# A change to a kernel

A Trainium2 kernel in raw Bass. Each change is traced through the code before it is run; then its result is given, and at the end why.

## The inputs

From the reference program:

~~~python
kernel_name = 'mk_conv_attn_hybrid_d2_conv_nchw128_r4_58730a'
~~~

The reference program's inputs, by name, type and shape:

~~~text
x: float32 [8, 32, 16, 16]
L0_conv_w_dw: float32 [16, 1, 5, 5]
L0_conv_ln_w: float32 [16]
L0_conv_w_off: float32 [3, 16]
L0_conv_wq: float32 [32, 32]
L0_conv_wk: float32 [32, 32]
L0_conv_wv: float32 [32, 32]
L0_conv_wo: float32 [32, 32]
L0_conv_rpe: float32 [4, 31, 31]
L1_ffn_gate_w: float32 [16, 32]
L1_ffn_gate_b: float32 [16]
L1_ffn_weight1: float32 [16, 33, 128]
L1_ffn_weight2: float32 [16, 129, 32]
~~~

## The kernel

This version passes the check below. Parts that the changes do not touch are left out, as marked.

~~~python
from contextlib import ExitStack
import numpy as np
import concourse.bass as bass
from concourse import mybir
F32 = mybir.dt.float32
BF16 = mybir.dt.bfloat16
U32 = mybir.dt.uint32
ALU = mybir.AluOpType
ACT = mybir.ActivationFunctionType
AX = mybir.AxisListType
P = 128
B, C = 8, 32
IMG = 16
M = IMG * IMG
NHALF = M // P
G = 2
GC = C // G
HG = 2
DH = C // (G * HG)
KS, STRIDE, PAD = 5, 4, 2
PADIMG = IMG + 2 * PAD
NK = IMG // STRIDE
N = NK * NK
RPE = 2 * IMG - 1
RPAD = RPE + 1
MAXSHIFT = 4
WIN = IMG + 1 + MAXSHIFT
NE, HID = 16, 128
E4 = P // C
EQ = NE // E4
TOPK = 8
NT = 2
B4 = B // NT
EPS = 1e-5
BUSY = {
    "xn_ready": 45, "off_ready": 22, "off_blk_ready": 28, "w_smp_ready": 20, "xs_ready": 8,
    "d_prob_ready": 12, "prob_copied": 3, "t1_ready": 20, "t1_copied": 7, "t2_ready": 12,
    "picked_ready": 16, "pooled_ready": 9, "hidden_ready": 3, "out2_ready": 15,
}
QK_SCALE = float(DH) ** -0.5
OFFSET = 1.0 / NK * 0.5 * (IMG - 1)
SCORE_BOUND = float(C)
TAKEN = -3e38
SHUT = 2.0 ** 40
def columns(*widths):
    places, at = {}, 0
    for name, width in widths:
        places[name] = (at, at + width)
        at += width
    return places, at
CONST_COLS, NCONST = columns(
    ("same_b", B), ("eps", 1), ("bound", 1), ("head", HG), ("ref_x", 1), ("at_row", 4), ("at_pixel", 3),
    ("points", 2 * N),
    ("ident", P), ("center", P), ("avg", P),
    ("same_b4", NT * B), ("minus_b4", B4), ("row_b", B), ("row_slot", E4), ("frac_x", IMG), ("steps", MAXSHIFT),
    ("shut", P), ("center_c", P))
CONST_CUTS = (0, CONST_COLS["ident"][0], CONST_COLS["same_b4"][0], CONST_COLS["shut"][0], NCONST)
WEIGHT_COLS, NWEIGHT = columns(
    ("wq", G * C), ("dw", KS * KS), ("ln_w", 1), ("w_off", 3), ("wkvo", 3 * G * C), ("rpe", G * HG * RPAD),
    ("gate_w", NE), ("gate_b", 1), ("bias1", NE), ("bias2", C))
WEIGHT_CUT = WEIGHT_COLS["wkvo"][0]
def table_columns():
    half = 0.5 * (IMG - 1)
    at = half * ((0.5 / IMG * 2 - 1) - ((np.arange(NK) + 0.5) / NK * 2 - 1)) + IMG - 1
    least = np.floor(at - OFFSET).astype(int)
    assert (np.floor(at + OFFSET) - least).max() <= MAXSHIFT
    return least.tolist(), at - least
def shape_constants():
    c = np.zeros((P, NCONST), np.float32)
    def put(name, a):
        lo, hi = CONST_COLS[name]
        c[:, lo:hi] = np.broadcast_to(np.asarray(a, np.float64).reshape(len(a), -1), (P, hi - lo))
    p = np.arange(P)
    avg = (p[:, None] // GC == p[None, :] // GC) / GC
    put("avg", avg)
# ... lines 76 to 84 left out
    ref_y, ref_x = np.repeat(ref, NK), np.tile(ref, NK)
# ... lines 86 to 99 left out
def build(nc, x_in, consts_in, weights_in, w1_in, w2_in, out):
    with ExitStack() as ctx:
        def sb(name, shape, dt=F32):
            return ctx.enter_context(nc.sbuf_tensor(name, shape, dt))
        def sem(name):
            return ctx.enter_context(nc.semaphore(name))
        ps = ctx.enter_context(nc.psum_tensor("ps", [P, 8 * 512], F32))
        def bank(n, cols=512):
            return ps[:, 512 * n:512 * n + cols]
# ... lines 109 to 113 left out
        def const(name):
            lo, hi = CONST_COLS[name]
            return cst[:, lo:hi]
        def weight(name):
            lo, hi = WEIGHT_COLS[name]
            return wts[:, lo:hi]
# ... lines 120 to 142 left out
        off_blk = sb("off_blk", [P, G, B, N])
        warm = sb("warm", [P, 8])
        zeros = sb("zeros", [P, P], BF16)
        th = sb("th", [P, 2, G * B * N])
        half_tanh = sb("half_tanh", [P, G * B * N])
# ... lines 148 to 152 left out
        w_smp = sb("w_smp", [P, NHALF, G * B * N])
        xs = sb("xs", [P, G, B * N])
        kv = sb("kv", [P, 2, G, NT, HG, B4 * N])
        vo = sb("vo", [P, G, NT, B4 * C])
        back_to_n = sb("back_to_n", [P, P])
        txh = sb("txh", [P, G])
        tx = sb("tx", [P, G])
        over = sb("over", [P, G, MAXSHIFT])
        odd_over = sb("odd_over", [P, G])
        odd = sb("odd", [P, G])
        pairs = sb("pairs", [P, G, MAXSHIFT // 2])
        whole = sb("whole", [P, G])
        frac = sb("frac", [P, G])
        dist = sb("dist", [P, G, IMG])
        tap_next = sb("tap_next", [P, G, IMG])
        tap_prev = sb("tap_prev", [P, G, IMG])
        tap_both = sb("tap_both", [P, G, IMG])
        tap_here = sb("tap_here", [P, G, IMG])
        win = sb("win", [P, IMG * HG, IMG + 1])
        here = sb("here", [P, G, HG, IMG, IMG])
        left = sb("left", [P, G, HG, IMG, IMG])
        right = sb("right", [P, G, HG, IMG, IMG])
        d_max = sb("d_max", [P, NHALF, 32])
        d_sub = sb("d_sub", [P, NHALF, 32, N])
        d_exp = sb("d_exp", [P, NHALF, 32, N])
        d_sum = sb("d_sum", [P, NHALF, 32])
        d_rec = sb("d_rec", [P, NHALF, 32])
        d_prob = sb("d_prob", [P, NHALF, 32, N])
        prob_t = sb("prob_t", [P, NHALF, G, NT, P])
        x_nat = sb("x_nat", [P, NT, M])
        wo_sum = sb("wo_sum", [P, G])
        wo_c = sb("wo_c", [P, G, C])
        woblk_c = sb("woblk_c", [P, G, B, C])
        vo_c = sb("vo_c", [P, G, NT, B4 * C])
        x2 = sb("x2", [P, NHALF, B, C])
        ln_c = sb("ln_c", [P, 2, NHALF, B, C])
        ln_sq = sb("ln_sq", [P, NHALF, B, C + 1])
        ln_ss = sb("ln_ss", [P, 2, NHALF, B])
        ln_std = sb("ln_std", [P, 2, NHALF, B])
        ln_rstd = sb("ln_rstd", [P, 2, NHALF, B])
        c_scaled = sb("c_scaled", [P, NHALF, B, C])
        u_sq = sb("u_sq", [P, NHALF, B, C + 1])
        t1 = sb("t1", [P, NHALF, B, C])
        t1_t = sb("t1_t", [P, NT, M])
        e_tok = sb("e_tok", [P, B, NHALF, M])
        e_sum = sb("e_sum", [P, B, NHALF])
        e_rec = sb("e_rec", [P, B, NHALF])
        ot = sb("ot", [P, NT, M])
        o_n = sb("o_n", [P, NHALF, B, C])
        t2 = sb("t2", [P, NHALF, B, C])
        t2_t = sb("t2_t", [P, NT, M])
        logits = sb("logits", [P, M])
        g_low = sb("g_low", [P, 1])
        g_exp = sb("g_exp", [P, M])
        g_sum = sb("g_sum", [P, 1])
        g_rec = sb("g_rec", [P, 1])
        chosen = sb("chosen", [P, M])
        top = sb("top", [P, TOPK])
        rest = sb("rest", [P, M])
        picked = sb("picked", [P, M])
        picked_t = sb("picked_t", [P, NHALF, P])
        pooled = sb("pooled", [P, EQ, E4, B])
        hidden = sb("hidden", [P, NE, B])
        own = sb("own", [P, E4, C])
        out2 = sb("out2", [P, C])
        out2_blk = sb("out2_blk", [P, B, C])
        y_sb = sb("y_sb", [P, NT, M])
        xnt_ps = bank(0).rearrange("p (h g c) -> p h g c", h=NHALF, g=G)
        off_ps = [bank(n, G * B * N) for n in (0, 1, 4)]
        row_ps = [ps[:, 1024 * g:1024 * g + 1024].rearrange("p (r c) -> p r c", c=RPAD) for g in range(G)]
        pt_ps = ps[:, 0:1024].rearrange("p (h g t m) -> p h g t m", h=NHALF, g=G, t=NT)
        t1t_ps = [bank(t, M) for t in range(NT)]
        ot_ps = [bank(t, M) for t in range(NT)]
        y_ps = [bank(t, M) for t in range(NT)]
        qpad_ps = [bank(2 + g, PADIMG * PADIMG).rearrange("p (y x) -> p y x", y=PADIMG) for g in range(G)]
        q_ps = [qpad_ps[g][:, PAD:PAD + IMG, PAD:PAD + IMG] for g in range(G)]
        att_ps = [bank(2 + h, B * C) for h in range(NHALF)]
# ... lines 230 to 244 left out
        s_banks = [(2, 3), (6, 7), (2, 3), (4, 5)]
        first_banks = [(2, 3), (4, 5)]
        def banks(pair, cols):
            return ps[:, 512 * pair[0]:512 * pair[0] + 1024].rearrange("p (b q) -> p b q", b=2)[:, :, 0:cols]
        x_loaded = [sem(f"x_loaded{g}") for g in range(G)]
        const_loaded = [sem(f"const_loaded{n}") for n in range(4)]
        weights_loaded = [sem(f"weights_loaded{n}") for n in range(2)]
        w1_loaded, w2_loaded = sem("w1_loaded"), sem("w2_loaded")
        stored = sem("stored")
        dve_step, pool_step, act_step = sem("dve_step"), sem("pool_step"), sem("act_step")
        gn_var_ready, gn_std_ready, xn_ready = sem("gn_var_ready"), sem("gn_std_ready"), sem("xn_ready")
        wq_ready, wkvo_ready, gate_blk_ready = sem("wq_ready"), sem("wkvo_ready"), sem("gate_blk_ready")
        back_to_n_ready = sem("back_to_n_ready")
        rpe_blk_ready, qpad_zeroed = sem("rpe_blk_ready"), sem("qpad_zeroed")
        pooled_zeroed, zeros_set = sem("pooled_zeroed"), sem("zeros_set")
        q_done, q_copied = sem("q_done"), sem("q_copied")
        xn_turned, xn_tok_copied, x_nat_loaded = sem("xn_turned"), sem("xn_tok_copied"), sem("x_nat_loaded")
        wo_c_ready, eps_set = sem("wo_c_ready"), sem("eps_set")
        off_ready = sem("off_ready")
        centered, squared, var_done = sem("centered"), sem("squared"), sem("var_done")
        off_std_ready, off_n_ready = sem("off_std_ready"), sem("off_n_ready")
        off_blk_ready, off_done = sem("off_blk_ready"), sem("off_done")
        tanh_ready, txh_ready, half_tanh_ready = sem("tanh_ready"), sem("txh_ready"), sem("half_tanh_ready")
        points_ready, a_rel_ready = sem("points_ready"), sem("a_rel_ready")
        a_smp_ready = sem("a_smp_ready")
        w_smp_ready = sem("w_smp_ready")
        hat_rel_ready, masks_ready, taps_ready = sem("hat_rel_ready"), sem("masks_ready"), sem("taps_ready")
        sampled, xs_ready = sem("sampled"), sem("xs_ready")
        k_done, v_done, k_ready, v_ready = sem("k_done"), sem("v_done"), sem("k_ready"), sem("v_ready")
        vo_done, vo_copied = sem("vo_done"), sem("vo_copied")
        rows_done, win_copied = sem("rows_done"), sem("win_copied")
        shifts_done, left_edge_zeroed = sem("shifts_done"), sem("left_edge_zeroed")
        hat_smp_ready = sem("hat_smp_ready")
        part_ready = [sem(f"part_ready{g}") for g in range(G)]
        logits_done, d_sub_ready = sem("logits_done"), sem("d_sub_ready")
        d_exp_ready, d_rec_ready = sem("d_exp_ready"), sem("d_rec_ready")
        d_prob_ready = [sem(f"d_prob_ready{h}") for h in range(NHALF)]
        prob_turned, prob_copied, att_done = sem("prob_turned"), sem("prob_copied"), sem("att_done")
        ln_c_ready, ln_sq_ready, ln_ss_ready, ln_std_ready = (
            sem("ln_c_ready"), sem("ln_sq_ready"), sem("ln_ss_ready"), sem("ln_std_ready"))
        t1_ready, t1_turned = sem("t1_ready"), sem("t1_turned")
        t1_copied = [sem(f"t1_copied{t}") for t in range(NT)]
        scores_done, exp_ready, e_sum_ready = sem("scores_done"), sem("exp_ready"), sem("e_sum_ready")
        c_scaled_ready, e_rec_ready = sem("c_scaled_ready"), sem("e_rec_ready")
        ot_done, ot_copied, o_turned, x2_ready = sem("ot_done"), sem("ot_copied"), sem("o_turned"), sem("x2_ready")
        t2_ready, t2_turned, g_done = sem("t2_ready"), sem("t2_turned"), sem("g_done")
        t2_copied = [sem(f"t2_copied{t}") for t in range(NT)]
        logits_copied, g_low_ready, g_exp_ready = sem("logits_copied"), sem("g_low_ready"), sem("g_exp_ready")
        picked_ready, picked_turned, picked_copied = sem("picked_ready"), sem("picked_turned"), sem("picked_copied")
        pooled_done, pooled_ready, hidden_done = sem("pooled_done"), sem("pooled_ready"), sem("hidden_done")
        hidden_ready = sem("hidden_ready")
        out2_done, out2_ready = sem("out2_done"), sem("out2_ready")
        y_done, y_ready = sem("y_done"), sem("y_ready")
        def conv_view(g, i):
            rows = qpad_ps[g][:, STRIDE * i:STRIDE * i + KS, :]
            return bass.AP(tensor=rows.tensor, offset=rows.offset,
                           ap=[list(rows.ap[0]), [STRIDE, NK], [PADIMG, KS], [1, KS]])
        block = ctx.enter_context(nc.Block())
        def tap(engine, product, g, window, shift, weights, x0=0):
            return engine.tensor_tensor(
                product[:, g, :, :, x0:], window[:, :, x0 + shift:IMG + shift].rearrange("p (y h) x -> p h y x", h=HG),
                weights[:, g, x0:].unsqueeze(1).unsqueeze(1).to_broadcast([P, HG, IMG, IMG - x0]), ALU.mult)
        def by_denominator(engine, h):
            return engine.tensor_tensor(d_prob[:, h], d_exp[:, h], d_rec[:, h].unsqueeze(2).to_broadcast([P, 32, N]),
                                        ALU.mult)
        def scale_by_sum(engine, t):
            batches = slice(B4 * t, B4 * t + B4)
            return engine.tensor_tensor(
                c_scaled[:, :, batches], ln_c[:, 0, :, batches],
                e_sum[:, batches].rearrange("p b h -> p h b").unsqueeze(3).to_broadcast([P, NHALF, B4, C]), ALU.mult)
        @block.sync
        def _(sp):
            def load_const(n):
                cols = slice(CONST_CUTS[n], CONST_CUTS[n + 1])
                sp.dma_start(cst[:, cols], consts_in[:, cols]).then_inc(const_loaded[n], 16)
            sp.dma_start(x_sb[:, 0, :], x_in[0]).then_inc(x_loaded[0], 16)
            load_const(0)
            load_const(1)
# ... lines 323 to 334 left out
        def _(pool):
            steps = [0]
            def link(ins):
                steps[0] += 1
                ins.then_inc(pool_step, 1)
                pool.wait_ge(pool_step, steps[0])
# ... lines 341 to 343 left out
            def blocks(dst, src, n_groups, width):
                return nc.gpsimd.tensor_tensor(
                    dst, src.unsqueeze(2).to_broadcast([P, n_groups, B, width]),
                    same_b.unsqueeze(1).unsqueeze(3).to_broadcast([P, n_groups, B, width]), ALU.mult)
# ... lines 348 to 379 left out
            link(nc.gpsimd.tensor_tensor(whole[:, :], pairs[:, :, 0], pairs[:, :, 1], ALU.add))
            link(nc.gpsimd.tensor_tensor(frac[:, :], tx[:, :], whole[:, :], ALU.subtract))
            link(nc.gpsimd.tensor_tensor(dist[:, :, :], frac[:, :].unsqueeze(2).to_broadcast([P, G, IMG]),
                                         const("frac_x").unsqueeze(1).to_broadcast([P, G, IMG]), ALU.subtract))
            nc.gpsimd.tensor_scalar(tap_next[:, :, :], dist[:, :, :], 0.0, None, ALU.max)
            link(nc.gpsimd.tensor_scalar(tap_prev[:, :, :], dist[:, :, :], -1.0, 0.0, ALU.mult, ALU.max))
            pool.wait_ge(hat_smp_ready, 1)
            for h in range(NHALF):
                nc.gpsimd.tensor_tensor(w_smp[:, h], hat_smp[:, h], hat_smp[:, 2], ALU.mult).then_inc(w_smp_ready, 1)
            link(nc.gpsimd.tensor_tensor(tap_both[:, :, :], tap_next[:, :, :], tap_prev[:, :, :], ALU.add))
            nc.gpsimd.tensor_scalar(tap_here[:, :, :], tap_both[:, :, :], -1.0, 1.0, ALU.mult,
                                    ALU.add).then_inc(taps_ready, 1)
            pool.wait_ge(win_copied, 1)
            pool.wait_ge(taps_ready, 1)
            tap(nc.gpsimd, left, 0, win, -1, tap_prev, 1).then_inc(part_ready[0], 1)
            tap(nc.gpsimd, right, 0, win, 1, tap_next).then_inc(part_ready[0], 1)
            tap(nc.gpsimd, here, 0, win, 0, tap_here).then_inc(part_ready[0], 1)
            pool.wait_ge(wo_c_ready, 1)
            for g in range(G):
                blocks(woblk_c[:, g].unsqueeze(1), wo_c[:, g].unsqueeze(1), 1, C).then_inc(wkvo_ready, 1)
            pool.wait_ge(d_rec_ready, 1)
            by_denominator(nc.gpsimd, 0).then_inc(d_prob_ready[0], 1)
            pool.wait_ge(ln_c_ready, NHALF)
            pool.wait_ge(e_sum_ready, NHALF + 1)
            scale_by_sum(nc.gpsimd, 0).then_inc(c_scaled_ready, 1)
            pool.wait_ge(e_rec_ready, 1)
            for h in range(NHALF):
                last = nc.gpsimd.tensor_tensor(
                    o_n[:, h], ln_c[:, 1, h],
                    e_rec[:, :, h].unsqueeze(2).to_broadcast([P, B, C]), ALU.mult)
            link(last)
            for h in range(NHALF):
                nc.gpsimd.tensor_tensor(x2[:, h], o_n[:, h], ln_c[:, 0, h], ALU.subtract).then_inc(x2_ready, 1)
        @block.scalar
        def _(act):
            act.dma_start(x_sb[:, 1, :], x_in[1]).then_inc(x_loaded[1], 16)
            act.dma_start(wts[:, 0:WEIGHT_CUT], weights_in[:, 0:WEIGHT_CUT]).then_inc(weights_loaded[0], 16)
            warmed = [0]
            def load_table(func):
                n = warmed[0]
                warmed[0] += 1
                nc.scalar.activation(warm[:, n:n + 1], zeros[:, 0:1], func)
            act.wait_ge(zeros_set, 1)
            load_table(ACT.Sqrt)
            act.dma_start(w2_sb[:, :, :], w2_in[:, 0:HID, :].rearrange("e h o -> h e o")).then_inc(w2_loaded, 16)
            act.wait_ge(const_loaded[0], 16)
            act.wait_ge(gn_var_ready, 1)
            nc.scalar.activation(gn_std[:, :], meanvar[:, :, 1], ACT.Sqrt, bias=const("eps")).then_inc(gn_std_ready, 1)
            def copy_q(g):
                act.wait_ge(off_ready, g + 1)
                nc.scalar.activation(q_sb[:, g].rearrange("p (y x) -> p y x", y=IMG), q_ps[g],
                                     ACT.Copy).then_inc(q_copied, 1)
            act.wait_ge(xn_turned, 1)
            nc.scalar.activation(xn_tok[:, :, :, :], xnt_ps, ACT.Copy, scale=0.5).then_inc(xn_tok_copied, 1)
            copy_q(0)
            act.wait_ge(centered, 1)
            nc.scalar.activation(off_sq[:, :], cen_ps, ACT.Square).then_inc(squared, 1)
            act.wait_ge(var_done, 1)
            nc.scalar.activation(off_std[:, :], var_ps, ACT.Sqrt, bias=const("eps")).then_inc(off_std_ready, 1)
            load_table(ACT.Gelu)
            act.wait_ge(off_n_ready, 1)
            nc.scalar.activation(off_blk[:, :, :, :], off_nblk[:, :, :, :], ACT.Gelu).then_inc(off_blk_ready, 1)
            copy_q(1)
            for j in range(2):
                act.wait_ge(off_done, j + 1)
                nc.scalar.activation(th[:, j], off_ps[j], ACT.Tanh).then_inc(tanh_ready, 1)
            act.wait_ge(off_done, 3)
            nc.scalar.activation(txh[:, :], tx_ps, ACT.Tanh).then_inc(txh_ready, 1)
            def distance(a, k, axis, place):
                act.wait_ge(points_ready, axis + 1)
                return nc.scalar.activation(a[:, k], points[:, axis], ACT.Abs, bias=const(place)[:, k:k + 1],
                                            scale=-1.0)
            for k in range(4):
                distance(a_rel, k, 0, "at_row").then_inc(a_rel_ready, 1)
            for k in range(3):
                distance(a_smp, k, 0 if k < NHALF else 1, "at_pixel").then_inc(a_smp_ready, 1)
            act.wait_ge(a_smp_ready, 3)
            nc.scalar.activation(hat_smp[:, :, :], a_smp[:, :, :], ACT.Relu, bias=1.0, scale=-1.0).then_inc(
                hat_smp_ready, 1)
            act.wait_ge(off_done, 4)
            nc.scalar.activation(half_tanh[:, :], off_ps[2], ACT.Tanh, scale=0.5).then_inc(half_tanh_ready, 1)
            load_table(ACT.Exp)
            act.wait_ge(shifts_done, 1)
            nc.scalar.activation(win[:, :, :], row_ps[0][:, :, 0:IMG + 1], ACT.Copy).then_inc(win_copied, 1)
            def copy_heads(w, ready):
                for hh in range(HG):
                    nc.scalar.activation(kv[:, w, :, :, hh], kv_ps[w].rearrange("p g (t j) -> p g t j", t=NT), ACT.Copy,
                                         scale=const("head")[:, hh:hh + 1]).then_inc(ready, 1)
            act.wait_ge(k_done, 1)
            copy_heads(0, k_ready)
            act.wait_ge(d_sub_ready, 1)
            nc.scalar.activation(d_exp[:, 0], d_sub[:, 0], ACT.Exp).then_inc(d_exp_ready, 1)
            act.wait_ge(v_done, 1)
            copy_heads(1, v_ready)
            act.wait_ge(d_sub_ready, 2)
            nc.scalar.activation(d_exp[:, 1], d_sub[:, 1], ACT.Exp).then_inc(d_exp_ready, 1)
            load_table(ACT.Sqrt)
            act.wait_ge(vo_done, 1)
            nc.scalar.activation(vo_c[:, :, :, :], voc_ps, ACT.Copy).then_inc(vo_copied, 1)
            for h in range(NHALF):
                act.wait_ge(prob_turned, h + 1)
                nc.scalar.activation(prob_t[:, h], pt_ps[:, h], ACT.Copy).then_inc(prob_copied, 1)
            act.wait_ge(vo_done, 2)
            nc.scalar.activation(vo[:, :, :, :], vo_ps, ACT.Copy).then_inc(vo_copied, 1)
            for h in range(NHALF):
                act.wait_ge(att_done, h + 1)
                centred = att_ps[h].rearrange("p (b c) -> p b c", b=B)
                nc.scalar.activation(ln_sq[:, h, :, 0:C], centred, ACT.Square,
                                     scale=float(C) ** -0.5).then_inc(ln_sq_ready, 1)
                nc.scalar.activation(ln_c[:, 0, h], centred, ACT.Copy).then_inc(ln_c_ready, 1)
            for h in range(NHALF):
                act.wait_ge(ln_ss_ready, h + 1)
                nc.scalar.activation(ln_std[:, 0, h], ln_ss[:, 0, h], ACT.Sqrt).then_inc(ln_std_ready, 1)
            load_table(ACT.Exp)
            act.wait_ge(t1_turned, 1)
            nc.scalar.activation(t1_t[:, 0], t1t_ps[0], ACT.Copy).then_inc(t1_copied[0], 1)
            def exponent(dst, scores):
                return nc.scalar.activation(dst, scores, ACT.Exp, bias=const("bound"))
            for h in range(NHALF):
                act.wait_ge(scores_done, h + 1)
                exponent(e_tok[:, 0:2, h], banks(first_banks[h], M)).then_inc(exp_ready, 1)
            for n in range(1, B // 2):
                act.wait_ge(scores_done, NHALF + n)
                exponent(e_tok[:, 2 * n:2 * n + 2].rearrange("p b h q -> p b (h q)"),
                         banks(s_banks[n], 512)).then_inc(exp_ready, 1)
            for t in range(NT):
                act.wait_ge(ot_done, t + 1)
                nc.scalar.activation(ot[:, t], ot_ps[t], ACT.Copy).then_inc(ot_copied, 1)
            load_table(ACT.Sqrt)
            for h in range(NHALF):
                act.wait_ge(ln_c_ready, NHALF + h + 1)
                nc.scalar.activation(u_sq[:, h, :, 0:C], ln_c[:, 1, h], ACT.Square,
                                     scale=float(C) ** -0.5).then_inc(ln_sq_ready, 1)
            for h in range(NHALF):
                act.wait_ge(ln_ss_ready, NHALF + h + 1)
                nc.scalar.activation(ln_std[:, 1, h], ln_ss[:, 1, h], ACT.Sqrt).then_inc(ln_std_ready, 1)
            load_table(ACT.Exp)
            act.wait_ge(t2_turned, 1)
            nc.scalar.activation(t2_t[:, 0], t2t_ps[0], ACT.Copy).then_inc(t2_copied[0], 1)
            act.wait_ge(g_done, 1)
            nc.scalar.activation(logits[:, :], g_ps, ACT.Copy).then_inc(logits_copied, 1)
            act.wait_ge(g_low_ready, 1)
            nc.scalar.activation(g_exp[:, :], logits[:, :], ACT.Exp, bias=g_low[:, 0:1],
                                 accum_out=g_sum[:, 0:1]).then_inc(g_exp_ready, 1)
            load_table(ACT.Gelu)
            act.wait_ge(hidden_done, 1)
            nc.scalar.activation(hidden[:, :, :], hid_ps.rearrange("p q e b -> p (q e) b"),
                                 ACT.Gelu).then_inc(hidden_ready, 1)
            act.wait_ge(y_done, 2)
            nc.scalar.activation(y_sb[:, 1, :], y_ps[1], ACT.Copy).then_inc(act_step, 1)
            act.wait_ge(act_step, 1)
            act.dma_start(out[1], y_sb[:, 1, :]).then_inc(stored, 16)
        @block.tensor
        def _(pe):
            mm = nc.tensor.matmul
            def nx_rows(nx):
                return slice(nx * P // NK, (nx + 1) * P // NK)
            def keep_busy(wait, n_bank):
                for _ in range(BUSY[wait]):
                    mm(bank(n_bank, P), zeros[:, :], zeros[:, :], start=True, stop=True)
            pe.wait_ge(zeros_set, 1)
            keep_busy("xn_ready", 7)
            pe.wait_ge(wq_ready, 2)
            pe.wait_ge(qpad_zeroed, 1)
            for g in range(G):
                for gi in range(G):
                    pe.wait_ge(xn_ready, gi + 1)
                    last = mm(q_ps[g], wblk[:, 0, gi, g].rearrange("p b o -> p (b o)"),
                              xn[:, gi].rearrange("p (y x) -> p y x", y=IMG), start=(gi == 0), stop=(gi == G - 1))
                last.then_inc(q_done, 1)
            pe.wait_ge(const_loaded[1], 16)
            for h in range(NHALF):
                for g in range(G):
                    last = nc.tensor.transpose(xnt_ps[:, h, g], xn[:, g, h * P:(h + 1) * P], ident)
            last.then_inc(xn_turned, 1)
# ... lines 555 to 566 left out
            def offset(j, start=True):
                return mm(off_ps[j], weight("w_off")[:, j:j + 1].to_broadcast([P, P]), cols, start=start, stop=True)
# ... lines 569 to 598 left out
            def project(w):
                for g in range(G):
                    for gi in range(G):
                        last = mm(kv_ps[w][:, g], wblk[:, 1 + w, gi, g].rearrange("p b o -> p (b o)"), xs[:, gi],
                                  start=(gi == 0), stop=(gi == G - 1))
                return last
            def turn_on(part, g, h, start=False):
                for hh in range(HG):
                    last = mm(lg_ps[:, h, g, :, hh], part[:, g, hh, 8 * h:8 * h + 8].rearrange("p y x -> p (y x)"),
                              back_to_n[:, :].rearrange("p (t j) -> p t j", t=NT), start=(start and hh == 0),
                              stop=True, is_transpose=True, skip_group_check=True)
                return last
# ... lines 611 to 642 left out
            for outputs, blk in ((voc_ps, woblk_c), (vo_ps, woblk)):
# ... lines 644 to 648 left out
                last.then_inc(vo_done, 1)
            keep_busy("d_prob_ready", 0)
            for h in range(NHALF):
                pe.wait_ge(d_prob_ready[h], 1)
                for g in range(G):
                    for t in range(NT):
# ... lines 655 to 657 left out
                last.then_inc(prob_turned, 1)
            keep_busy("prob_copied", 7)
            pe.wait_ge(vo_copied, 1)
            for h in range(NHALF):
                pe.wait_ge(prob_copied, h + 1)
                for t in range(NT):
                    for g in range(G):
# ... lines 665 to 667 left out
            t1_rows = t1[:, :, :, :].rearrange("p h b c -> p h (b c)")
            keep_busy("t1_ready", 6)
            pe.wait_ge(t1_ready, NHALF)
            for t in range(NT):
                for h in range(NHALF):
                    last = nc.tensor.transpose(t1t_ps[t][:, h * P:(h + 1) * P], t1_rows[:, h, P * t:P * t + P], ident)
                last.then_inc(t1_turned, 1)
            def score_pair(n, h):
                for k in range(2):
                    last = mm(bank(s_banks[n][k])[:, M * h:M * h + M],
                              t1_t[C * ((2 * n + k) % B4):C * ((2 * n + k) % B4) + C, n // 2, h * P:(h + 1) * P],
                              t1_t[C * ((2 * n + k) % B4):C * ((2 * n + k) % B4) + C, n // 2, :],
                              start=(h == 0), stop=True, skip_group_check=True)
                return last
            def score_first(h):
                for k in range(2):
                    last = mm(bank(first_banks[h][k], M), t1_t[C * k:C * k + C, 0, h * P:(h + 1) * P],
                              t1_t[C * k:C * k + C, 0, :], start=True, stop=True, skip_group_check=True)
                return last
            def attend(b, h):
                rows = slice(C * (b % B4), C * (b % B4) + C)
                return mm(ot_ps[b // B4][rows], t1[:, h, b], e_tok[:, b, h], start=(h == 0), stop=(h == NHALF - 1))
            def turn_back(t):
                pe.wait_ge(ot_copied, t + 1)
                for h in range(NHALF):
                    last = nc.tensor.transpose(bank(4 + h)[:, t * P:(t + 1) * P], ot[:, t, h * P:(h + 1) * P], ident)
                last.then_inc(o_turned, 1)
            keep_busy("t1_copied", 6)
            pe.wait_ge(ln_c_ready, NHALF)
            pe.wait_ge(vo_copied, 2)
            pe.wait_ge(t1_copied[0], 1)
            score_first(0).then_inc(scores_done, 1)
            pe.wait_ge(t1_copied[1], 1)
            score_pair(1, 0)
            score_first(1).then_inc(scores_done, 1)
# ... lines 703 to 721 left out
            for t in range(NT):
                for g in range(G):
                    mm(y_ps[t].rearrange("p (h m) -> p h m", h=NHALF), vo[:, g, t], prob_t[:, :, g, t],
                       start=(g == 0), stop=False, skip_group_check=True)
            keep_busy("t2_ready", 6)
            t2_rows = t2[:, :, :, :].rearrange("p h b c -> p h (b c)")
            for h in range(NHALF):
                pe.wait_ge(t2_ready, h + 1)
                for t in range(NT):
                    turned = nc.tensor.transpose(t2t_ps[t][:, h * P:(h + 1) * P], t2_rows[:, h, P * t:P * t + P], ident)
# ... lines 732 to 780 left out
            for t in range(NT):
                pe.wait_ge(out2_ready, t + 1)
                mm(y_ps[t], out2_blk[:, B4 * t:B4 * t + B4].rearrange("p b o -> p (b o)"), picked[:, :],
                   start=False, stop=True, skip_group_check=True).then_inc(y_done, 1)
        @block.vector
        def _(dve):
            steps = [0]
            def link(ins):
                steps[0] += 1
                ins.then_inc(dve_step, 1)
                dve.wait_ge(dve_step, steps[0])
            tt = nc.vector.tensor_tensor
            ts = nc.vector.tensor_scalar
            stt = nc.vector.scalar_tensor_tensor
            reduce = nc.vector.tensor_reduce
            nc.vector.memset(zeros[:, :], 0.0).then_inc(zeros_set, 1)
            nc.vector.memset(ps[:, 1024:2048], 0.0).then_inc(qpad_zeroed, 1)
            for g in range(G):
                dve.wait_ge(x_loaded[g], 16)
                link(nc.vector.bn_stats(stats[:, g], x_sb[:, g]))
                last = nc.vector.bn_aggr(meanvar[:, g], stats[:, g])
            last.then_inc(gn_var_ready, 1)
            dve.wait_ge(weights_loaded[0], 16)
# ... lines 804 to 807 left out
            dve.wait_ge(gn_std_ready, 1)
            link(nc.vector.reciprocal(gn_rstd[:, :], gn_std[:, :]))
            for g in range(G):
                ts(xn[:, g], x_sb[:, g], meanvar[:, g, 0:1], gn_rstd[:, g:g + 1], ALU.subtract,
# ... lines 812 to 824 left out
            dve.wait_ge(off_std_ready, 1)
            link(nc.vector.reciprocal(off_rstd[:, :, :].rearrange("p g n -> p (g n)"), off_std[:, :]))
            tt(off_nblk[:, :, :, :], off_wblk[:, :, :, :], off_rstd[:, :, :].unsqueeze(2).to_broadcast([P, G, B, N]),
               ALU.mult).then_inc(off_n_ready, 1)
# ... lines 829 to 841 left out
            def shifted(g, width, mask, by):
                return nc.vector.copy_predicated(
                    row_ps[g][:, :, 0:width], mask.bitcast(U32).unsqueeze(2).to_broadcast([P, IMG * HG, width]),
                    row_ps[g][:, :, by:by + width])
            dve.wait_ge(masks_ready, 1)
            dve.wait_ge(rows_done, 1)
            link(shifted(0, IMG + 3, over[:, 0, 1:2], 2))
            link(shifted(0, IMG + 2, over[:, 0, 3:4], 1))
            shifted(0, IMG + 1, odd[:, 0:1], 1).then_inc(shifts_done, 1)
            dve.wait_ge(rows_done, 2)
            link(shifted(1, IMG + 3, over[:, 1, 1:2], 2))
            link(shifted(1, IMG + 2, over[:, 1, 3:4], 1))
            dve.wait_ge(sampled, 1)
            dve.wait_ge(half_tanh_ready, 1)
            stt(out=xs[:, :, :].rearrange("p g n -> p (g n)"), in0=half_tanh[:, :], scalar=1.0,
                in1=xs_ps.rearrange("p g n -> p (g n)"), op0=ALU.add, op1=ALU.mult).then_inc(xs_ready, 1)
            shifted(1, IMG + 1, odd[:, 1:2], 1).then_inc(shifts_done, 1)
            dve.wait_ge(shifts_done, 2)
            dve.wait_ge(taps_ready, 1)
            dve.wait_ge(left_edge_zeroed, 1)
            tap(nc.vector, left, 1, row_ps[1], -1, tap_prev, 1).then_inc(part_ready[1], 1)
            tap(nc.vector, right, 1, row_ps[1], 1, tap_next).then_inc(part_ready[1], 1)
            tap(nc.vector, here, 1, row_ps[1], 0, tap_here).then_inc(part_ready[1], 1)
            lg_rows = [lg_ps[:, h].rearrange("p g t k (b n) -> p (g t k b) n", n=N) for h in range(NHALF)]
            for h in range(NHALF):
                dve.wait_ge(logits_done, h + 1)
                link(reduce(d_max[:, h], lg_rows[h], AX.X, ALU.max))
                tt(d_sub[:, h], lg_rows[h], d_max[:, h].unsqueeze(2).to_broadcast([P, 32, N]),
                   ALU.subtract).then_inc(d_sub_ready, 1)
            for h in range(NHALF):
                dve.wait_ge(d_exp_ready, h + 1)
                link(reduce(d_sum[:, h], d_exp[:, h], AX.X, ALU.add))
                if h == 0:
                    nc.vector.reciprocal(d_rec[:, h], d_sum[:, h]).then_inc(d_rec_ready, 1)
                else:
                    link(nc.vector.reciprocal(d_rec[:, h], d_sum[:, h]))
                    by_denominator(nc.vector, h).then_inc(d_prob_ready[h], 1)
            def by_token(a):
                return a.unsqueeze(2).to_broadcast([P, B, C])
            dve.wait_ge(eps_set, 1)
            for h in range(NHALF):
                dve.wait_ge(ln_sq_ready, h + 1)
                reduce(ln_ss[:, 0, h], ln_sq[:, h], AX.X, ALU.add).then_inc(ln_ss_ready, 1)
            for h in range(NHALF):
                dve.wait_ge(ln_std_ready, h + 1)
                dve.wait_ge(ln_c_ready, h + 1)
                link(nc.vector.reciprocal(ln_rstd[:, 0, h], ln_std[:, 0, h]))
                tt(t1[:, h], ln_c[:, 0, h], by_token(ln_rstd[:, 0, h]), ALU.mult).then_inc(t1_ready, 1)
            dve.wait_ge(t1_turned, 2)
            nc.vector.tensor_copy(t1_t[:, 1], t1t_ps[1]).then_inc(t1_copied[1], 1)
            for h in range(NHALF):
                dve.wait_ge(exp_ready, h + 1)
                reduce(e_sum[:, 0:2, h], e_tok[:, 0:2, h], AX.X, ALU.add).then_inc(e_sum_ready, 1)
            for n in range(1, B // 2):
                dve.wait_ge(exp_ready, NHALF + n)
                reduce(e_sum[:, 2 * n:2 * n + 2], e_tok[:, 2 * n:2 * n + 2], AX.X, ALU.add).then_inc(e_sum_ready, 1)
            dve.wait_ge(e_sum_ready, NHALF + 3)
            sums = e_sum[:, :, :].rearrange("p b h -> p h b")
            scale_by_sum(nc.vector, 1).then_inc(c_scaled_ready, 1)
            for h in range(NHALF):
                stt(out=u_sq[:, h, :, C], in0=sums[:, h], scalar=EPS, in1=sums[:, h], op0=ALU.mult, op1=ALU.mult)
            dve.wait_ge(o_turned, NT)
            dve.wait_ge(c_scaled_ready, NT)
            for h in range(NHALF):
                tt(ln_c[:, 1, h], o_ps[h], c_scaled[:, h], ALU.add).then_inc(ln_c_ready, 1)
            for h in range(NHALF):
                dve.wait_ge(ln_sq_ready, NHALF + h + 1)
                reduce(ln_ss[:, 1, h], u_sq[:, h], AX.X, ALU.add).then_inc(ln_ss_ready, 1)
            for h in range(NHALF):
                dve.wait_ge(ln_std_ready, NHALF + h + 1)
                link(nc.vector.reciprocal(ln_rstd[:, 1, h], ln_std[:, 1, h]))
                tt(t2[:, h], ln_c[:, 1, h], by_token(ln_rstd[:, 1, h]), ALU.mult).then_inc(t2_ready, 1)
            nc.vector.reciprocal(e_rec[:, :, :], e_sum[:, :, :]).then_inc(e_rec_ready, 1)
            dve.wait_ge(t2_turned, NT)
            nc.vector.tensor_copy(t2_t[:, 1], t2t_ps[1]).then_inc(t2_copied[1], 1)
            dve.wait_ge(logits_copied, 1)
            link(nc.vector.max(top[:, :], logits[:, :]))
            ts(g_low[:, :], top[:, 0:1], -1.0, None, ALU.mult).then_inc(g_low_ready, 1)
            link(nc.vector.match_replace(rest[:, :], top[:, :], logits[:, :], TAKEN))
            dve.wait_ge(g_exp_ready, 1)
            stt(out=chosen[:, :], in0=rest[:, :], scalar=0.5 * TAKEN, in1=g_exp[:, :], op0=ALU.is_le, op1=ALU.mult)
            link(nc.vector.reciprocal(g_rec[:, :], g_sum[:, :]))
            ts(picked[:, :], chosen[:, :], g_rec[:, 0:1], None, ALU.mult).then_inc(picked_ready, 1)
            dve.wait_ge(picked_turned, 1)
            nc.vector.tensor_copy(picked_t[:, :, :], pickt_ps).then_inc(picked_copied, 1)
            dve.wait_ge(pooled_zeroed, 1)
            dve.wait_ge(pooled_done, 1)
            for e in range(E4):
                nc.vector.tensor_copy(
                    pooled[C * e:C * e + C, :, e, :],
                    pool_ps.rearrange("p (b q e) -> p e q b", q=EQ, e=E4)[:, e]).then_inc(pooled_ready, 1)
            dve.wait_ge(out2_done, 1)
            link(tt(own[:, :, :], out2_ps, const("row_slot").unsqueeze(2).to_broadcast([P, E4, C]), ALU.mult))
            link(reduce(out2[:, :], own[:, :, :].rearrange("p e o -> p o e"), AX.X, ALU.add))
            for t in range(NT):
                batches = slice(B4 * t, B4 * t + B4)
                tt(out2_blk[:, batches], out2[:, :].unsqueeze(1).to_broadcast([P, B4, C]),
                   const("row_b")[:, batches].unsqueeze(2).to_broadcast([P, B4, C]), ALU.mult).then_inc(out2_ready, 1)
            dve.wait_ge(y_done, 1)
            nc.vector.tensor_copy(y_sb[:, 0, :], y_ps[0]).then_inc(y_ready, 1)
def kernel(x, L0_conv_w_dw, L0_conv_ln_w, L0_conv_w_off, L0_conv_wq, L0_conv_wk, L0_conv_wv, L0_conv_wo, L0_conv_rpe,
           L1_ffn_gate_w, L1_ffn_gate_b, L1_ffn_weight1, L1_ffn_weight2):
    import concourse.bacc as bacc
    from concourse.bass_utils import run_bass_kernel_spmd
    x_rows = np.ascontiguousarray(np.asarray(x).reshape(B, G, GC, M).transpose(1, 0, 2, 3).reshape(G, P, M))
    w = np.zeros((P, NWEIGHT), np.float32)
    def put(name, a):
        lo, hi = WEIGHT_COLS[name]
        a = np.asarray(a).reshape(len(a), -1)
        w[:, lo:hi] = np.tile(a, (P // len(a), 1))
# ... lines 952 to 956 left out
    put("wkvo", wkvo.reshape(3, C, G, GC).transpose(3, 0, 2, 1))
    table = np.zeros((RPAD, G * HG, RPAD), np.float32)
    table[:RPE, :, :RPE] = np.asarray(L0_conv_rpe).transpose(1, 0, 2)
    put("rpe", table)
# ... lines 961 to 973 left out
    args = [nc.dram_tensor(name, a.shape, mybir.dt.from_np(a.dtype), kind="ExternalInput").ap()
            for name, a in arrays.items()]
    y = nc.dram_tensor("y", (NT, P, M), F32, kind="ExternalOutput").ap()
# ... lines 977 to 980 left out
~~~

## The check

Each version is built for the chip and then run in the instruction-level simulator with its race detector on. The run must end, and the outputs must be finite and agree with the reference within bounds. A version can fail by a data race, a semaphore race, a deadlock, NaN or inf, wrong values, a read of memory that it has not written, or a refusal by the build. The simulator fills memory that was never written with NaN and refuses most reads of bytes that still belong to an earlier tile. The race detector takes semaphore waits and drains, with what follows from them, as order. Queue order serves between TensorE's matmuls and transposes, except in the row-tile case below; on another engine it does not order a compute instruction's write after an earlier compute instruction's read, whatever the distance. It also counts as data races, when nothing orders them, two engines on one PSUM bank and 32-partition quadrant, reads included; two matmuls from different row tiles of one tiling mode into one bank and quadrant; and two Pool instructions in which different Q7 cores both read or both write the same 16 partitions, the cores being counted from each operand's start partition. A wait on an engine's compute instruction covers its earlier compute instructions. Most reads of SBUF or PSUM bytes last written under another tensor's name are refused, padding included.

## Change 1, to the kernel above

~~~diff
--- before.py
+++ after.py
@@ -34,7 +34,7 @@
 EPS = 1e-5
 BUSY = {
     "xn_ready": 45, "off_ready": 22, "off_blk_ready": 28, "w_smp_ready": 20, "xs_ready": 8,
-    "d_prob_ready": 12, "prob_copied": 3, "t1_ready": 20, "t1_copied": 7, "t2_ready": 12,
+    "d_prob_ready": 0, "prob_copied": 3, "t1_ready": 20, "t1_copied": 7, "t2_ready": 12,
     "picked_ready": 16, "pooled_ready": 9, "hidden_ready": 3, "out2_ready": 15,
 }
 QK_SCALE = float(DH) ** -0.5
@@ -188,7 +188,7 @@
         ln_c = sb("ln_c", [P, 2, NHALF, B, C])
         ln_sq = sb("ln_sq", [P, NHALF, B, C + 1])
         ln_ss = sb("ln_ss", [P, 2, NHALF, B])
-        ln_std = sb("ln_std", [P, 2, NHALF, B])
+        ln_log = sb("ln_log", [P, 2, NHALF, B])
         ln_rstd = sb("ln_rstd", [P, 2, NHALF, B])
         c_scaled = sb("c_scaled", [P, NHALF, B, C])
         u_sq = sb("u_sq", [P, NHALF, B, C + 1])
@@ -280,8 +280,8 @@
         d_exp_ready, d_rec_ready = sem("d_exp_ready"), sem("d_rec_ready")
         d_prob_ready = [sem(f"d_prob_ready{h}") for h in range(NHALF)]
         prob_turned, prob_copied, att_done = sem("prob_turned"), sem("prob_copied"), sem("att_done")
-        ln_c_ready, ln_sq_ready, ln_ss_ready, ln_std_ready = (
-            sem("ln_c_ready"), sem("ln_sq_ready"), sem("ln_ss_ready"), sem("ln_std_ready"))
+        ln_c_ready, ln_sq_ready, ln_ss_ready, ln_log_ready, ln_rstd_ready = (
+            sem("ln_c_ready"), sem("ln_sq_ready"), sem("ln_ss_ready"), sem("ln_log_ready"), sem("ln_rstd_ready"))
         t1_ready, t1_turned = sem("t1_ready"), sem("t1_turned")
         t1_copied = [sem(f"t1_copied{t}") for t in range(NT)]
         scores_done, exp_ready, e_sum_ready = sem("scores_done"), sem("exp_ready"), sem("e_sum_ready")
@@ -458,7 +458,7 @@
                 hat_smp_ready, 1)
             act.wait_ge(off_done, 4)
             nc.scalar.activation(half_tanh[:, :], off_ps[2], ACT.Tanh, scale=0.5).then_inc(half_tanh_ready, 1)
-            load_table(ACT.Exp)
+            load_table(ACT.Ln)
             act.wait_ge(shifts_done, 1)
             nc.scalar.activation(win[:, :, :], row_ps[0][:, :, 0:IMG + 1], ACT.Copy).then_inc(win_copied, 1)
             def copy_heads(w, ready):
@@ -473,7 +473,6 @@
             copy_heads(1, v_ready)
             act.wait_ge(d_sub_ready, 2)
             nc.scalar.activation(d_exp[:, 1], d_sub[:, 1], ACT.Exp).then_inc(d_exp_ready, 1)
-            load_table(ACT.Sqrt)
             act.wait_ge(vo_done, 1)
             nc.scalar.activation(vo_c[:, :, :, :], voc_ps, ACT.Copy).then_inc(vo_copied, 1)
             for h in range(NHALF):
@@ -487,10 +486,13 @@
                 nc.scalar.activation(ln_sq[:, h, :, 0:C], centred, ACT.Square,
                                      scale=float(C) ** -0.5).then_inc(ln_sq_ready, 1)
                 nc.scalar.activation(ln_c[:, 0, h], centred, ACT.Copy).then_inc(ln_c_ready, 1)
-            for h in range(NHALF):
-                act.wait_ge(ln_ss_ready, h + 1)
-                nc.scalar.activation(ln_std[:, 0, h], ln_ss[:, 0, h], ACT.Sqrt).then_inc(ln_std_ready, 1)
-            load_table(ACT.Exp)
+            def inverse_root(k, h):
+                act.wait_ge(ln_ss_ready, NHALF * k + h + 1)
+                nc.scalar.activation(ln_log[:, k, h], ln_ss[:, k, h], ACT.Ln).then_inc(ln_log_ready, 1)
+                act.wait_ge(ln_log_ready, NHALF * k + h + 1)
+                nc.scalar.activation(ln_rstd[:, k, h], ln_log[:, k, h], ACT.Exp, scale=-0.5).then_inc(ln_rstd_ready, 1)
+            for h in range(NHALF):
+                inverse_root(0, h)
             act.wait_ge(t1_turned, 1)
             nc.scalar.activation(t1_t[:, 0], t1t_ps[0], ACT.Copy).then_inc(t1_copied[0], 1)
             def exponent(dst, scores):
@@ -505,15 +507,12 @@
             for t in range(NT):
                 act.wait_ge(ot_done, t + 1)
                 nc.scalar.activation(ot[:, t], ot_ps[t], ACT.Copy).then_inc(ot_copied, 1)
-            load_table(ACT.Sqrt)
             for h in range(NHALF):
                 act.wait_ge(ln_c_ready, NHALF + h + 1)
                 nc.scalar.activation(u_sq[:, h, :, 0:C], ln_c[:, 1, h], ACT.Square,
                                      scale=float(C) ** -0.5).then_inc(ln_sq_ready, 1)
             for h in range(NHALF):
-                act.wait_ge(ln_ss_ready, NHALF + h + 1)
-                nc.scalar.activation(ln_std[:, 1, h], ln_ss[:, 1, h], ACT.Sqrt).then_inc(ln_std_ready, 1)
-            load_table(ACT.Exp)
+                inverse_root(1, h)
             act.wait_ge(t2_turned, 1)
             nc.scalar.activation(t2_t[:, 0], t2t_ps[0], ACT.Copy).then_inc(t2_copied[0], 1)
             act.wait_ge(g_done, 1)
@@ -883,9 +882,8 @@
                 dve.wait_ge(ln_sq_ready, h + 1)
                 reduce(ln_ss[:, 0, h], ln_sq[:, h], AX.X, ALU.add).then_inc(ln_ss_ready, 1)
             for h in range(NHALF):
-                dve.wait_ge(ln_std_ready, h + 1)
+                dve.wait_ge(ln_rstd_ready, h + 1)
                 dve.wait_ge(ln_c_ready, h + 1)
-                link(nc.vector.reciprocal(ln_rstd[:, 0, h], ln_std[:, 0, h]))
                 tt(t1[:, h], ln_c[:, 0, h], by_token(ln_rstd[:, 0, h]), ALU.mult).then_inc(t1_ready, 1)
             dve.wait_ge(t1_turned, 2)
             nc.vector.tensor_copy(t1_t[:, 1], t1t_ps[1]).then_inc(t1_copied[1], 1)
@@ -908,8 +906,7 @@
                 dve.wait_ge(ln_sq_ready, NHALF + h + 1)
                 reduce(ln_ss[:, 1, h], u_sq[:, h], AX.X, ALU.add).then_inc(ln_ss_ready, 1)
             for h in range(NHALF):
-                dve.wait_ge(ln_std_ready, NHALF + h + 1)
-                link(nc.vector.reciprocal(ln_rstd[:, 1, h], ln_std[:, 1, h]))
+                dve.wait_ge(ln_rstd_ready, NHALF + h + 1)
                 tt(t2[:, h], ln_c[:, 1, h], by_token(ln_rstd[:, 1, h]), ALU.mult).then_inc(t2_ready, 1)
             nc.vector.reciprocal(e_rec[:, :, :], e_sum[:, :, :]).then_inc(e_rec_ready, 1)
             dve.wait_ge(t2_turned, NT)
~~~

### Trace

1. Hunks in order.
- `BUSY["d_prob_ready"]` goes from 12 to 0: filler matmuls into bank 0, columns 0 to 127.
- `ln_std` is replaced by `ln_log`, same shape `[P, 2, NHALF, B]` and dtype.
- Semaphore `ln_std_ready` is dropped; `ln_log_ready` and `ln_rstd_ready` are added.
- `load_table(ACT.Exp)` after `half_tanh` becomes `load_table(ACT.Ln)`; `warm` column.
- Two `load_table(ACT.Sqrt)` and two `load_table(ACT.Exp)` are removed.
- ScalarE gets `inverse_root(k, h)`: Ln of `ln_ss` to `ln_log`, then Exp with scale -0.5 to `ln_rstd`.
- VectorE loses four linked reciprocals; its waits move to `ln_rstd_ready`.

2. Filler. `for _ in range(BUSY[wait])` with 0 runs no trip. Did anything need those zeros in bank 0? The next writer there is the transpose group into `pt_ps` (banks 0 and 1), after `pe.wait_ge(d_prob_ready[h], 1)`. The transposes' own lines are left out, but the loop bounds and `prob_turned` are printed. Earlier use of bank 0 is `row_ps[0]`, read by ScalarE into `win`. Pool's taps wait for `win_copied`, the logits depend on those taps' `part_ready[0]` (the turning waits are left out), and `d_prob` for h=0 comes from Pool after `d_rec_ready`. Pool itself waited for `win_copied` earlier, so `d_prob_ready[0]` also carries that read's completion directly. The removed fillers sat before that wait, so their removal takes away early writes and no ordering that a reader uses.

3. Warm columns. Before: Sqrt, Gelu, Exp, Sqrt, Exp, Sqrt, Exp, Gelu, which is 8 of `warm`'s 8 columns. After: Sqrt, Gelu, Ln, Gelu, columns 0 to 3. Each is written once, and nothing printed reads them; in bounds.

4. What does each warm-up compute? `nc.scalar.activation(warm[:, n:n + 1], zeros[:, 0:1], func)` has no bias and no scale, and `zeros` is filled by `nc.vector.memset(zeros[:, :], 0.0)`, ordered by `act.wait_ge(zeros_set, 1)`. Sqrt(0) = 0, Gelu(0) = 0, Exp(0) = 1: all former calls gave finite values. The third call, n = 2, is now Ln(0), which is minus infinity in every partition. `warm[:, 2]` therefore receives 128 non-finite values. The Trainium skill on ScalarE's tables says ±0 gives a per-function special result and does not list the one for Ln; mathematically it is -inf. The column reaches no output. The check, however, names NaN or inf among failures, and the listed class includes one met on the way. No line masks the input: no `bias=1.0` is passed. This is an open finding, dependent on whether the simulator inspects each instruction's result.

5. `inverse_root(0, h)`, h = 0: `act.wait_ge(ln_ss_ready, 1)`; h = 1: value 2. VectorE increments `ln_ss_ready` once per reduce, so 1 and 2 cover `ln_ss[:, 0, 0]` and `[:, 0, 1]`. Ln increments `ln_log_ready` to 1, ScalarE waits for 1, then Exp reads `ln_log[:, 0, 0]`. The same-engine read after write is closed by that wait. Exp increments `ln_rstd_ready` to 1. For k = 1: `NHALF * 1 + h + 1` gives 3 and 4, matching the third and fourth reduces. Each new semaphore has one incrementing engine, in order, so no foreign increment can satisfy a wait.

6. Can the Ln argument be zero or negative? `ln_sq[:, h, :, 0:C]` holds squares over C; column C is set behind `eps_set` (setting lines left out), and the reduce spans C + 1 columns. For k = 1, column C is `EPS * sum * sum`, positive for positive exponential sums. Exp(-0.5 · Ln(v)) equals the reciprocal of the square root; the value is algebraically unchanged. Scale applies before the function, so -0.5 multiplies the logarithm. Table error there is small beside usual bounds.

7. Operand legality: `ln_log[:, k, h]`, `ln_ss[:, k, h]` and `ln_rstd[:, k, h]` are SBUF `[P, 8]` fp32, same partitions. No accumulator, no PSUM. The Trainium skill's ScalarE page lists a set with both exp and ln, and loads are placed by the build, so removing explicit warm-ups does not leave a function without its table.

8. VectorE, k = 0. `dve.wait_ge(ln_rstd_ready, h + 1)` and `dve.wait_ge(ln_c_ready, h + 1)` precede `tt(t1[:, h], ...)`, which reads `ln_rstd[:, 0, h]` from ScalarE. Did the removed `link` also order something else? `ln_c[:, 0, h]` comes from ScalarE, under its own wait. `t1` has no earlier reader. `steps[0]` counts only issued links, so later waits keep matching `dve_step`.

9. VectorE, k = 1. `u_sq[:, h, :, C]` is written by `stt` on VectorE and later reduced there. `tt(ln_c[:, 1, h])` follows and increments `ln_c_ready` to 3 and 4; ScalarE waits for these, squares, increments `ln_sq_ready` to 3 and 4, and VectorE waits for them before the reduce. That covers the `stt`, and also `ln_c[:, 1, h]` before `tt(t2[:, h], ...)`. `e_rec` reads `e_sum` under `e_sum_ready` 5 already taken. All closed without the removed links.

10. Deadlock: the chain reduce → Ln → Exp → `t1` is acyclic; ScalarE reaches `inverse_root(0, 0)` after both squares and copies, and VectorE's reduces need `eps_set` and `ln_sq_ready` 1 and 2. For k = 1 ScalarE issues both squares before waiting for 3. No printed line still waits for `ln_std_ready`, and none reads `ln_std`.

11. Weighing: ordering, counts, memory and algebra close. What remains is `load_table(ACT.Ln)` on a zero input, certain on every schedule and met before the layer norm. The forecast is a non-finite value on the way, with doubt because `warm[:, 2]` is never used; were it tolerated, the riskiest new access would be Exp's read of `ln_log`, closed by `act.wait_ge(ln_log_ready, NHALF * k + h + 1)`.

Verdict before the run: it produces NaN or inf (chance of passing: 33 in 100).

### Result

The version produced NaN or inf.

~~~text
NonfiniteError: dt.bfloat16@zeros_set:[[128, 128], [1, 1]]_acted has 128 nonfinite elements, 100%
~~~

## Trying a fix

Step 4 found this fault. The message's `bfloat16` and `[[128, 128], [1, 1]]` fit its BF16 operand `zeros[:, 0:1]`, and the 128 nonfinite elements, 100%, are its 128 logarithms of zero. A repair must give Ln a positive argument; a bias inside `load_table` serves every function.

~~~diff
--- before.py
+++ after.py
@@ -419,5 +419,5 @@
                 n = warmed[0]
                 warmed[0] += 1
-                nc.scalar.activation(warm[:, n:n + 1], zeros[:, 0:1], func)
+                nc.scalar.activation(warm[:, n:n + 1], zeros[:, 0:1], func, bias=1.0)
             act.wait_ge(zeros_set, 1)
             load_table(ACT.Sqrt)
~~~

With the bias, each warm-up evaluates its function at 1: Sqrt gives 1, Ln gives 0 and Gelu about 0.84, all finite. The kernel already passes `bias=1.0` to the Relu for `hat_smp`, so the form is legal there, though not yet shown on a BF16 input. No count, wait or space changes. The remaining risk is a second fault hidden behind this early stop, such as a nonpositive `ln_ss` or a missing order; steps 5 to 10 speak against both. Chance of passing: 88 in 100.

The patched version passed the check.

The run confirms that `bias=1.0` is accepted beside a BF16 input and that no second fault hid behind the infinity; the patched version was not run on a chip. The patch removes the non-finite result and gives up no wait. Since nothing printed reads `warm`, it changes no output and only quiets the check. "A repair must give Ln a positive argument" holds only if the warm-up stays Ln: Exp is finite at 0. The filler set to 0 passed only together with the rest.

## Why change 1 failed

The deciding rule, that an activation's non-finite result is refused even if nothing printed reads it, comes from the check and the message. Before the change the warm-ups were Sqrt, Gelu and Exp, finite at 0. By the Trainium skill's ScalarE page the function is applied to scale * in + bias. On a chip the printed code has no reader of `warm`, and the skill page gives special values as ordinary results, so only the checker objects.

The trace in hindsight. Step 4 decided it, and the result settles its open doubt, since an unread `warm` column is still inspected. Step 2's "so `d_prob_ready[0]` also carries that read's completion directly" holds, by Pool's `pool.wait_ge(win_copied, 1)`. Step 2 and step 6 leaned on left-out lines for the turning waits and for column C of `ln_sq`; the patched version keeps both places and passed.

To carry over. When a table warm-up on a zero buffer is switched to another activation function, evaluate that function at the actual input after scale and bias: Ln at 0 is non-finite, and this check refuses it even in a scratch column.
